# Gated cross-attention followed by a gated top-2 mixture-of-experts layer

A Trainium2 kernel in raw Bass, and a series of changes to it. Each change is traced through the code, then its result is given.

The kernel handles the 64 batches as 32 pairs, each of four 128-row query tiles, in a software pipeline whose first two rounds are written out as `first_round` and `second_round`. During the fill it projects the first `FILL_BLOCKS` blocks of 128 context rows into keys and values; later blocks are taken one per pair through `block_of`. PE does all matrix products and transposes into named PSUM banks, ACT and DVE copy results out as a high part and a remainder, Pool computes the inverse square roots and part of the elementwise work, and SP moves data. Each engine runs its own program in order. Only counting semaphores order the engines against each other, many of them wrapped in `Signal`, which turns a pair and a step into a count.

## The inputs

The reference program's inputs, by name, type and shape:

~~~text
x: float32 [64, 256, 256]
ctx_1024: float32 [64, 77, 256]
g_xattn: float32 [1]
g_ffn: float32 [1]
L0_xattn_Wq: float32 [256, 256]
L0_xattn_Wkv: float32 [256, 512]
L0_xattn_Wfc: float32 [256, 256]
L0_xattn_fc_b: float32 [256]
L0_xattn_qn_w: float32 [64]
L0_xattn_kn_w: float32 [64]
L0_ffn_Wr: float32 [8, 256]
L0_ffn_We: float32 [8, 256, 256]
~~~

## The kernel

This version passes the check below. Parts that the changes do not touch are left out, as marked.

~~~python
from contextlib import ExitStack
import concourse.bass as bass
from concourse import mybir
F32 = mybir.dt.float32
F32R = mybir.dt.float32r
BF16 = mybir.dt.bfloat16
ALU = mybir.AluOpType
ACT = mybir.ActivationFunctionType
AX = mybir.AxisListType
P = 128
B, LQ, D = 64, 256, 256
LK = 77
H, DH = 4, 64
E, TOPK = 8, 2
CAP = int(LQ * TOPK / E * 1.5) + 1
EPS = 1e-5
KC = D // P
BP = 2
PAIRS = B // BP
SUB = LQ // P
T = BP * SUB
TOK = T * P
HK = H * LK
PC = -(-HK // P)
CTX_ROWS = B * LK
BLOCKS = -(-CTX_ROWS // P)
LOAD = 4
V_HELD = 3
K_HELD = 3
CTX_HELD = 2 * LOAD
FILL_BLOCKS = 13
SPLIT_TERMS = ((0, 0), (0, 1), (1, 0))
BIG = 3.0e38
V_BLOCKS = ((0, 0), (1, 0), (1, 1), (2, 1))
def v_pieces():
    for h in range(H):
        row = h * LK
# ... lines 38 to 47 left out
class Signal:
    def __init__(self, sem, per_pair, unit=1):
        self.sem, self.per_pair, self.unit = sem, per_pair, unit
    def at(self, pair, k=None):
        return (pair.n * self.per_pair + (self.per_pair if k is None else k)) * self.unit
    def before(self, pair, back=1):
        n = pair.n - (back - 1)
        if isinstance(n, int):
            n = max(n, 0)
        return n * (self.per_pair * self.unit)
def build(nc, x, ctx_in, g_xattn, g_ffn, Wq, Wkv, Wfc, fc_b, qn_w, kn_w, Wr, We, out):
    es = ExitStack()
    with es:
        def sb(name, shape, dt=F32):
            return es.enter_context(nc.sbuf_tensor(name, shape, dt))
        def bank(name):
            return es.enter_context(nc.psum_tensor(name, [P, 512], F32))
        def sem(name):
            return es.enter_context(nc.semaphore(name))
        def sig(name, per_pair, unit=1):
            return Signal(sem(name), per_pair, unit)
# ... lines 69 to 71 left out
        kT_d = nc.dram_tensor("kT_rows", (P, KC, CTX_ROWS), F32, kind="Internal").ap()
        v_d = nc.dram_tensor("v_rows", (CTX_ROWS, 2, D), F32, kind="Internal").ap()
# ... lines 74 to 156 left out
        lgT_ps = bkC[0:2 * E, :]
        lg_ps = bkC[:, 0:T * 2 * E].rearrange("p (t a e) -> p t a e", a=2, e=E)
        pos_ps = bkC[:, T * 2 * E:T * 3 * E]
        front_banks = [bkA, bkB]
        front_banks_in_fill = [bkM[0], bkM[1]]
        kv_banks_in_fill = [bkD, bkE, bkM[0], bkM[1]]
        s_bank = [bkA, bkB, bkD, bkE]
        o_bank = [bkF, bkC]
        fc_bank = [bkA, bkB]
        x2T_bank = [bkF, bkC]
        ROUTE_HALF, GAP_STEP, ROUTE_STEPS = 7, 9, 14
        w_in = sem("w_in")
        stage_in = [sem(f"stage_in{n}") for n in range(6)]
# ... lines 170 to 196 left out
        V_PIECES = list(v_pieces())
# ... lines 198 to 202 left out
        q_ss_done = sig("q_ss_done", SUB)
        qT_ps = sig("qT_ps", SUB)
        qT_done = sig("qT_done", SUB)
        q_ve_done = sig("q_ve_done", SUB)
        q_r_done = sig("q_r_done", SUB)
        s_ps = sig("s_ps", T)
        s_max_done = sig("s_max_done", T)
        s_bias_done = sig("s_bias_done", T)
        exp_done = sig("exp_done", T)
        p_inv_done = sig("p_inv_done", T)
        probs_done = sig("probs_done", T)
        pT_ps = sig("pT_ps", T)
        pT_hi = sig("pT_hi", T)
        pT_lo = sig("pT_lo", T)
# ... lines 217 to 235 left out
        GATE_STEPS = 8
        gate_chain = sig("gate_chain", GATE_STEPS)
        pos_done = sig("pos_done", 1)
        CH = T * E // 2
# ... lines 240 to 255 left out
        FRONT_WEIGHTS = 4
        UNGATED = 2
        STAGE0_USERS = 3
        SLOTS = T * E // 2
        def block_rows(c):
            return min(P, CTX_ROWS - c * P)
# ... lines 262 to 277 left out
        def kv_bank_user_before(c):
            same = [b for b in range(c) if kv_bank_of(b) == kv_bank_of(c)]
            return same[-1] if same else None
        def ctx_rows_of(c):
            return ctx_sb[:, c % CTX_HELD] if in_fill(c) else ctx_late[:, c % 2]
        def block_of(f):
            c = FILL_BLOCKS - 1 + f.n
            return c if 1 <= f.n and c < BLOCKS else None
        def last_block(f):
            return ((f.n + 1) * BP * LK - 1) // P
        TWO_BANKS, SCORE_BLOCK = 8, 10
        HI_AT = {1: 1, 6: 2, 7: 3}
        LN1_STATS, LN1_SHIFT, LN1_ROWS = 1, 2, 2
        def p_chunks(t):
            return s_bank[t][:, 0:PC * P].rearrange("p (c q) -> p c q", c=PC)
        def o_half(b):
            return o_bank[b][:].rearrange("p (m q) -> p m q", m=KC)
        def front_bank(f, i):
            return (front_banks_in_fill if f.n == 1 else front_banks)[i]
        def qT_half(f, i):
# ... lines 298 to 303 left out
        ZEROS, BIAS_G, SETUP_V = 3, 4, 5
# ... lines 305 to 307 left out
        LEAD = 2
# ... lines 309 to 311 left out
        def pipeline(engine, fill, step):
            def pair(n):
                return Pair(0, n) if n < PAIRS else None
            fill()
# ... lines 316 to 319 left out
        def _(sp):
            def load(pair):
                for used in (xb_done, xn1_done):
                    sp.wait_ge(used.sem, used.before(pair, 2))
                    sp.sem_inc(waits_alone, 1)
                sp.dma_start(x_sb[:, pair.parity].rearrange("p (b s) d -> p b (s d)", b=BP),
                             x_v[pair.n]).then_inc(x_in[pair.parity], 16)
            def load_weights(ns):
                for n in ns:
                    view, src = weights[n][0:2]
                    if n == len(weights) - 1:
                        sp.wait_ge(stage_used, STAGE0_USERS)
                    if src.shape[-1] == E:
                        with nc.allow_non_contiguous_dma("router weights, once"):
                            for k in range(KC):
                                sp.dma_start(view[:, k], src[:, k]).then_inc(stage_in[n], 16)
                    else:
                        sp.dma_start(view, src).then_inc(stage_in[n], 16)
            def load_ctx(g):
                if g > 1:
# ... lines 340 to 347 left out
            def load_late(c):
                sp.wait_ge(cT_ps, c - 1)
                sp.sem_inc(waits_alone, 1)
                rows = block_rows(c)
                sp.dma_start(ctx_late[0:rows, c % 2], ctx_rows[c * P:c * P + rows]).then_inc(ctx_late_in[c % 2], 16)
            load_weights([0])
            load_ctx(0)
            load(Pair(0, 0))
            with nc.allow_non_contiguous_dma("small one-time loads"):
                for dst, src in ((tanh_g[:, 0:1], g_xattn.partition_broadcast(P)),
                                 (tanh_g[:, 1:2], g_ffn.partition_broadcast(P)),
                                 (bias_bc[:], fc_b.partition_broadcast(P)),
                                 (qk_w[0:DH, 0:1], qn_w.rearrange("(d o) -> d o", o=1)),
                                 (qk_w[DH:P, 0:1], qn_w.rearrange("(d o) -> d o", o=1)),
# ... lines 362 to 446 left out
        def _(pool):
# ... lines 448 to 462 left out
            def ln1(f):
                pool.wait_ge(var1_done.sem, var1_done.at(f))
                pool.wait_ge(xn1_done.sem, xn1_done.before(f))
                pow_m_half(rstd1[:], ve1[:], T, P).then_inc(rstd1_done.sem, 1)
# ... lines 467 to 471 left out
            def ln2(p):
                pool.wait_ge(var2_done.sem, var2_done.at(p))
                pool.wait_ge(xn2_done.sem, xn2_done.before(p))
                pow_m_half(rstd2[:], ve2[:], T, P).then_inc(rstd2_done.sem, 1)
            def k_rsqrt(c):
                rows, at = block_rows(c), c % 2
                pool.wait_ge(k_ss_done, c + 1)
                nc.gpsimd.tensor_scalar(k_ve[0:rows, at], k_ss[0:rows, at], 1.0 / DH, EPS, ALU.mult, ALU.add
                                        ).then_inc(k_ve_done, 1)
                pool.wait_ge(k_ve_done, c + 1)
                if c > 1:
                    pool.wait_ge(kn_done, c - 1)
                pow_m_half(k_r[0:rows, at], k_ve[0:rows, at], H, rows).then_inc(k_r_done, 1)
            def q_rsqrt(f, i):
                pool.wait_ge(q_ve_done.sem, q_ve_done.at(f, i + 1))
                half = slice(i * SUB * H, (i + 1) * SUB * H)
                pow_m_half(q_r[:].rearrange("p t h -> p (t h)")[:, half], q_ve[:, half], SUB * H, P
                           ).then_inc(q_r_done.sem, 1)
# ... lines 490 to 494 left out
            def finish_tile(m, t):
                o, a = a_out[:, t % 2], a_sum[:, t % 2]
                for i in range(1, 4):
                    if i == 1:
                        pool.wait_ge(a_ready.sem, a_ready.at(m, 2 * t + 1))
                        pool.wait_ge(y_done[(t + 2) % T].sem, tile_before_last(m, t))
                    else:
                        pool.wait_ge(a_ready.sem, a_ready.at(m, 2 * t + 2))
                        pool.wait_ge(a_summed.sem, a_summed.at(m, 3 * t + i - 1))
                    nc.gpsimd.tensor_tensor(a, o[:, 0] if i == 1 else a, o[:, i], ALU.add
                                            ).then_inc(a_summed.sem, 1)
                pool.wait_ge(v_added.sem, v_added.at(m, 4 * (t + 1)))
                pool.wait_ge(a_summed.sem, a_summed.at(m, 3 * t + 3))
                pool.wait_ge(y_out[t // SUB].sem, y_out[t // SUB].before(m))
                nc.gpsimd.tensor_tensor(y[:, t], a, acc_v[:, t], ALU.add).then_inc(y_done[t].sem, 1)
# ... lines 510 to 529 left out
                    normalise(f, 2)
                    normalise(f, 3)
                if m:
                    finish_tile(m, 2)
                    finish_tile(m, 3)
            def first_round(f, g):
                k_rsqrt(0)
                k_rsqrt(1)
                ln1(f)
                k_rsqrt(2)
                k_rsqrt(3)
                q_rsqrt(f, 0)
                k_rsqrt(4)
                q_rsqrt(f, 1)
                for c in range(5, SCORE_BLOCK):
                    k_rsqrt(c)
                ln1(g)
                for t in range(T):
                    if SCORE_BLOCK + t < FILL_BLOCKS:
                        k_rsqrt(SCORE_BLOCK + t)
                    normalise(f, t)
                for t in range(T):
                    make_xb(f, t)
            def second_round(p, f):
                ln2(p)
                q_rsqrt(f, 0)
                if block_of(f):
                    k_rsqrt(block_of(f))
                q_rsqrt(f, 1)
                for t in range(T):
                    make_xb(f, t)
                for t in range(T):
                    normalise(f, t)
            def fill():
                first_round(Pair(0, 0), Pair(0, 1))
# ... lines 565 to 569 left out
        def _(act):
            def gates():
                act.wait_ge(w_in, 16 * 7)
                nc.scalar.activation(tanh_g[:], tanh_g[:], ACT.Tanh).then_inc(tanh_ready, 1)
                act.wait_ge(tanh_ready, 1)
            def weights_hi(ns):
                for n in ns:
                    view, src, scale, w = weights[n]
                    act.wait_ge(stage_in[n], 16 * (KC if src.shape[-1] == E else 1))
                    if scale is None:
                        nc.scalar.activation(w[:, 0], view, ACT.Copy).then_inc(hi_ready, 1)
                    else:
                        nc.scalar.activation(w[:, 0], view, ACT.Copy, scale=scale).then_inc(hi_ready, 1)
            def copy(dst, src, **kw):
                return nc.scalar.activation(dst, src, ACT.Copy, **kw)
            def ln1(f):
                act.wait_ge(shift1_done.sem, shift1_done.at(f))
                act.wait_ge(xT_ps.sem, xT_ps.before(f))
                act.wait_ge(qT_ps.sem, qT_ps.before(f))
                for t in range(T):
                    nc.scalar.activation(xn1[:, t], x_sb[:, f.parity, t], ACT.Identity,
                                         scale=rstd1[:, t:t + 1], bias=shift1[:, t:t + 1]
                                         ).then_inc(xn1_done.sem, 1)
            def ln2(p):
                act.wait_ge(shift2_done.sem, shift2_done.at(p))
                act.wait_ge(x2T_ps.sem, x2T_ps.before(p))
                for t in range(T):
                    nc.scalar.activation(xn2[:, t], x1[:, p.parity, t], ACT.Identity,
                                         scale=rstd2[:, t:t + 1], bias=shift2[:, t:t + 1]
                                         ).then_inc(xn2_done.sem, 1)
            def ctx_hi(c):
                rows, at = block_rows(c), c % 2
                act.wait_ge(cT_ps, c + 1)
                if c > 1:
                    act.wait_ge(kv_ps, c - 1)
                copy(cT[:, at, 0, :, 0:rows],
                     cT_psum(c)[:, :, 0:rows]).then_inc(cT_hi, 1)
            def kv(c):
                rows = block_rows(c)
                bank = kv_bank(c)[0:rows]
                act.wait_ge(kv_ps, c + 1)
                if c > 2:
                    act.wait_ge(kT_ps, c - 2)
                nc.scalar.activation(k_sq[0:rows, c % 3], bank[:, 0:D], ACT.Square).then_inc(k_sq_done, 1)
                if c >= V_HELD:
                    act.wait_ge(v_stored[c % V_HELD], stored(c - V_HELD, V_HELD))
                copy(v_nat[0:rows, c % V_HELD, 0], bank[:, D:2 * D]).then_inc(v_hi, 1)
            def kT_part(c):
                rows = block_rows(c)
                act.wait_ge(kT_ps, c + 1)
                if c >= K_HELD:
                    act.wait_ge(kT_stored[c % K_HELD], stored(c - K_HELD, K_HELD))
                copy(kT_sb[:, c % K_HELD, :, 0:rows],
                     kT_psum(c)[:, :, 0:rows],
                     scale=qk_w[:, 2:3]).then_inc(kT_copied, 1)
            def contexts(blocks):
                for i in blocks:
                    if i + 1 < FILL_BLOCKS:
                        ctx_hi(i + 1)
                    if i == 2:
                        act.wait_ge(setup_v, SETUP_V)
                    if i >= 2:
                        kT_part(i - 2)
                    if i < FILL_BLOCKS:
                        kv(i)
                    if i in HI_AT:
                        weights_hi([HI_AT[i]])
            def xT_part(f, k):
                act.wait_ge(xT_ps.sem, xT_ps.at(f, k + 1))
                act.wait_ge(q_ps.sem, q_ps.before(f))
                copy(xT[:, 0, k], front_bank(f, k)[:]).then_inc(xT_hi.sem, 1)
            def q(f, i):
                act.wait_ge(q_ps.sem, q_ps.at(f, i + 1))
                act.wait_ge(q_ss_done.sem, q_ss_done.before(f))
                nc.scalar.activation(q_sq[:, i], front_bank(f, i)[:], ACT.Square).then_inc(q_sq_done.sem, 1)
                act.wait_ge(xT_ps.sem, xT_ps.at(f))
                copy(q_nat[:, 2 * i:2 * i + 2], front_bank(f, i)[:].rearrange("p (t d) -> p t d", d=D)
                     ).then_inc(q_nat_done.sem, 1)
            def q_part(f, i):
                act.wait_ge(qT_ps.sem, qT_ps.at(f, i + 1))
                act.wait_ge(s_ps.sem, s_ps.before(f))
                copy(qT[:, :, i * LQ:(i + 1) * LQ], qT_half(f, i)).then_inc(qT_done.sem, 1)
            def exps(f, t):
                act.wait_ge(s_bias_done.sem, s_bias_done.at(f, t + 1))
                if t == 0:
                    act.wait_ge(pT_ps.sem, pT_ps.before(f))
                for h in range(H):
                    ins = nc.scalar.activation(probs[:, t, h * LK:(h + 1) * LK],
                                               s_bank[t][:, h * LK:(h + 1) * LK], ACT.Exp,
                                               scale=q_r[:, t, h:h + 1], bias=s_bias[:, t, h:h + 1],
                                               accum_out=p_sum[:, t, h:h + 1])
                ins.then_inc(exp_done.sem, 1)
            def pT_part(f, t):
                act.wait_ge(pT_ps.sem, pT_ps.at(f, t + 1))
                act.wait_ge(o_ps.sem, o_ps.before(f))
                copy(pT[:, 0, t // SUB, :, t % SUB], p_chunks(t)).then_inc(pT_hi.sem, 1)
            def o_part(f, b):
                act.wait_ge(o_ps.sem, o_ps.at(f, b + 1))
                act.wait_ge(fc_ps.sem, fc_ps.before(f))
                copy(oT[:, 0, :, b * LQ:(b + 1) * LQ], o_half(b)).then_inc(o_hi.sem, 1)
            def x2T_part(p, k):
                act.wait_ge(x2T_ps.sem, x2T_ps.at(p, k + 1))
                act.wait_ge(moe_ps.sem, moe_ps.before(p, 2))
                act.wait_ge(lg_done.sem, lg_done.before(p, 2))
                copy(x2T[:, p.parity, 0, k], x2T_bank[k][:]).then_inc(x2T_hi.sem, 1)
# ... lines 675 to 678 left out
            def router_exp(p):
                act.wait_ge(top2.sem, top2.at(p, GAP_STEP))
                act.wait_ge(gate_chain.sem, gate_chain.before(p))
                nc.scalar.activation(egap[:], gap[:], ACT.Exp).then_inc(egap_done.sem, 1)
            def experts(m, c):
                t = c // (E // 2)
# ... lines 685 to 762 left out
                    if f:
                        o_part(f, 0)
            def first_round(f, g):
                ctx_hi(0)
                weights_hi([0])
                gates()
                contexts(range(0, 3))
                ln1(f)
                xT_part(f, 0)
                xT_part(f, 1)
                contexts(range(3, 4))
                q(f, 0)
                contexts(range(4, 5))
                q(f, 1)
                q_part(f, 0)
                contexts(range(5, 6))
                q_part(f, 1)
                contexts(range(6, SCORE_BLOCK))
                ln1(g)
                for t in range(T):
                    exps(f, t)
                    contexts(range(SCORE_BLOCK + t, SCORE_BLOCK + t + 1))
                contexts(range(SCORE_BLOCK + T, FILL_BLOCKS + 2))
                for t in range(T):
                    pT_part(f, t)
                xT_part(g, 0)
                xT_part(g, 1)
                o_part(f, 0)
            def second_round(p, f):
                o_part(p, 1)
                if block_of(f):
                    ctx_hi(block_of(f))
                q(f, 0)
                if block_of(f):
                    kv(block_of(f))
                weights_hi([FRONT_WEIGHTS, FRONT_WEIGHTS + 1])
                q(f, 1)
                q_part(f, 0)
                ln2(p)
                if block_of(f):
                    kT_part(block_of(f))
                q_part(f, 1)
                x2T_part(p, 0)
                x2T_part(p, 1)
                exps(f, 0)
                logits(p)
                exps(f, 1)
                exps(f, 2)
# ... lines 811 to 824 left out
        def _(dve):
            dve.memset(kd[:].rearrange("p b c d e -> p (b c d e)"), 0.0).then_inc(setup_v, 1)
            dve.memset(vf[:].bitcast(F32).rearrange("p a b c -> p (a b c)"), 0.0).then_inc(setup_v, 1)
            dve.memset(probs[:, :, HK:PC * P], 0.0).then_inc(setup_v, 1)
            def gated_constants():
                dve.wait_ge(tanh_ready, 1)
# ... lines 831 to 835 left out
            def weights_lo(ns):
                for n in ns:
                    view, _, scale, w = weights[n]
                    dve.wait_ge(hi_ready, n + 1)
                    if scale is None:
                        nc.vector.tensor_tensor(w[:, 1], view, w[:, 0].bitcast(F32), ALU.subtract
                                                ).then_inc(stage_used, 1)
                    else:
                        nc.vector.scalar_tensor_tensor(out=w[:, 1], in0=view, scalar=scale,
                                                       in1=w[:, 0].bitcast(F32), op0=ALU.mult,
                                                       op1=ALU.subtract).then_inc(stage_used, 1)
            def expert_lo(k, ep):
                dve.wait_ge(hi_ready, FRONT_WEIGHTS + k + 1)
                pair = slice(ep * 2 * D, (ep + 1) * 2 * D)
                nc.vector.scalar_tensor_tensor(out=we[:, 1, k, pair], in0=stage[:, 1 - k, pair],
                                               scalar=tanh_g[:, 1:2], in1=we[:, 0, k, pair].bitcast(F32),
                                               op0=ALU.mult, op1=ALU.subtract).then_inc(stage_used, 1)
            def lo(dst, src, hi):
                return nc.vector.tensor_tensor(dst, src, hi.bitcast(F32), ALU.subtract)
            def layernorm_stats(pair, src, stats, mv, ve, stats_done, var_done, tiles):
                for t in tiles:
                    nc.vector.bn_stats(stats[:, t], src[:, t]).then_inc(stats_done.sem, 1)
                for t in tiles:
                    dve.wait_ge(stats_done.sem, stats_done.at(pair, t + 1))
                    dve.sem_inc(waits_alone, 1)
                    nc.vector.bn_aggr(mv[:, t], stats[:, t]).then_inc(var_done.sem, 1)
                if tiles[-1] == T - 1:
                    dve.wait_ge(var_done.sem, var_done.at(pair, T))
                    nc.vector.tensor_scalar(ve[:], mv[:, :, 1], EPS, None, ALU.add).then_inc(var_done.sem, 1)
            def ln1(f):
                dve.wait_ge(x_in[f.parity], 16 * f.half + 16)
                dve.wait_ge(xn1_done.sem, xn1_done.before(f))
                layernorm_stats(f, x_sb[:, f.parity], stats1, mv1, ve1, stats1_done, var1_done, range(T))
            def shift(mv, rstd, dst):
                return nc.vector.scalar_tensor_tensor(out=dst, in0=mv[:, :, 0], scalar=-1.0, in1=rstd[:],
                                                      op0=ALU.mult, op1=ALU.mult)
            def ln1_shift(f):
                dve.wait_ge(rstd1_done.sem, rstd1_done.at(f))
                shift(mv1, rstd1, shift1[:]).then_inc(shift1_done.sem, 1)
            def ln2_shift(p):
                dve.wait_ge(rstd2_done.sem, rstd2_done.at(p))
                shift(mv2, rstd2, shift2[:]).then_inc(shift2_done.sem, 1)
# ... lines 878 to 895 left out
            def kv(c):
                rows = block_rows(c)
                dve.wait_ge(k_sq_done, c + 1)
                if c > 1:
                    dve.wait_ge(k_ve_done, c - 1)
                nc.vector.tensor_reduce(k_ss[0:rows, c % 2], k_sq[0:rows, c % 3].rearrange("k (h d) -> k h d", d=DH),
                                        AX.X, ALU.add).then_inc(k_ss_done, 1)
                dve.wait_ge(v_hi, c + 1)
                v = v_nat[0:rows, c % V_HELD]
                lo(v[:, 1], kv_bank(c)[0:rows, D:2 * D], v[:, 0]).then_inc(v_lo, 1)
            def k_scale(c):
                rows = block_rows(c)
                dve.wait_ge(k_r_done, c + 1)
                nc.vector.tensor_tensor(
                    kn[0:rows, c % 3].rearrange("k (h d) -> k h d", d=DH),
                    kv_bank(c)[0:rows, 0:D].rearrange("k (h d) -> k h d", d=DH),
                    k_r[0:rows, c % 2].unsqueeze(2).to_broadcast([rows, H, DH]), ALU.mult).then_inc(kn_done, 1)
            def contexts(blocks):
                for i in blocks:
                    if i + 1 < FILL_BLOCKS:
                        ctx_lo(i + 1)
                    if 1 <= i < FILL_BLOCKS + 1:
                        k_scale(i - 1)
                    if i < FILL_BLOCKS:
                        kv(i)
                    if i in HI_AT:
                        weights_lo([HI_AT[i]])
            def xT_part(f, k):
                dve.wait_ge(xT_hi.sem, xT_hi.at(f, k + 1))
                lo(xT[:, 1, k], front_bank(f, k)[:], xT[:, 0, k]).then_inc(xT_lo.sem, 1)
            def q_sums(f, i):
                dve.wait_ge(q_sq_done.sem, q_sq_done.at(f, i + 1))
                dve.wait_ge(q_ve_done.sem, q_ve_done.before(f))
                nc.vector.tensor_reduce(q_ss[:, i * SUB * H:(i + 1) * SUB * H],
                                        q_sq[:, i].rearrange("p (g d) -> p g d", d=DH), AX.X, ALU.add
                                        ).then_inc(q_ss_done.sem, 1)
            def q_mean(f, i):
                dve.wait_ge(q_ss_done.sem, q_ss_done.at(f, i + 1))
                dve.wait_ge(q_r_done.sem, q_r_done.before(f))
                dve.wait_ge(exp_done.sem, exp_done.before(f))
                half = slice(i * SUB * H, (i + 1) * SUB * H)
                nc.vector.tensor_scalar(q_ve[:, half], q_ss[:, half], 1.0 / DH, EPS, ALU.mult, ALU.add
                                        ).then_inc(q_ve_done.sem, 1)
            def row_max(f, t):
                dve.wait_ge(s_ps.sem, s_ps.at(f, t + 1))
                dve.wait_ge(exp_done.sem, exp_done.before(f))
                nc.vector.tensor_reduce(s_max[:, t], s_bank[t][:, 0:HK].rearrange("p (h k) -> p h k", k=LK),
                                        AX.X, ALU.max).then_inc(s_max_done.sem, 1)
                dve.wait_ge(s_max_done.sem, s_max_done.at(f, t + 1))
                dve.wait_ge(q_r_done.sem, q_r_done.at(f, t // SUB + 1))
                nc.vector.scalar_tensor_tensor(out=s_bias[:, t], in0=s_max[:, t], scalar=-1.0, in1=q_r[:, t],
                                               op0=ALU.mult, op1=ALU.mult).then_inc(s_bias_done.sem, 1)
            def inverse(f, t):
                dve.wait_ge(exp_done.sem, exp_done.at(f, t + 1))
                nc.vector.reciprocal(p_inv[:, t], p_sum[:, t]).then_inc(p_inv_done.sem, 1)
            def pT_part(f, t):
                dve.wait_ge(pT_hi.sem, pT_hi.at(f, t + 1))
                lo(pT[:, 1, t // SUB, :, t % SUB], p_chunks(t), pT[:, 0, t // SUB, :, t % SUB]
                   ).then_inc(pT_lo.sem, 1)
            def o_part(f, b):
                dve.wait_ge(o_hi.sem, o_hi.at(f, b + 1))
                batch = slice(b * LQ, (b + 1) * LQ)
                lo(oT[:, 1, :, batch], o_half(b), oT[:, 0, :, batch]).then_inc(o_lo.sem, 1)
            def x2T_part(p, k):
                dve.wait_ge(x2T_hi.sem, x2T_hi.at(p, k + 1))
                lo(x2T[:, p.parity, 1, k], x2T_bank[k][:], x2T[:, p.parity, 0, k]).then_inc(x2T_lo.sem, 1)
# ... lines 962 to 1046 left out
            def slot(k, m, p, f):
# ... lines 1048 to 1088 left out
                if k == 9:
                    if f:
                        row_max(f, 0)
                    if p:
                        route(p, 0)
                    if f:
                        row_max(f, 1)
                        row_max(f, 2)
                        inverse(f, 0)
                if k == 10:
                    chunk(k, m, p)
                    if f:
                        row_max(f, 3)
                        inverse(f, 1)
                if k == 11:
                    if p:
                        route(p, 1)
                    if f:
                        inverse(f, 2)
# ... lines 1108 to 1119 left out
                        pT_part(f, 2)
                        pT_part(f, 3)
                    chunk(k, m, p)
                    if f:
                        o_part(f, 0)
            def first_round(f, g):
                weights_lo([0])
                ctx_lo(0)
                gated_constants()
                contexts(range(0, 2))
                ln1(f)
                contexts(range(2, 3))
                ln1_shift(f)
                xT_part(f, 0)
                xT_part(f, 1)
                contexts(range(3, 4))
                q_sums(f, 0)
                q_mean(f, 0)
                contexts(range(4, 5))
                q_sums(f, 1)
                q_mean(f, 1)
                contexts(range(5, SCORE_BLOCK))
                ln1(g)
                row_max(f, 0)
                ln1_shift(g)
                contexts(range(SCORE_BLOCK, SCORE_BLOCK + 1))
                for t in range(1, T):
                    row_max(f, t)
                    contexts(range(SCORE_BLOCK + t, SCORE_BLOCK + t + 1))
                    inverse(f, t - 1)
                contexts(range(SCORE_BLOCK + T, FILL_BLOCKS + 1))
                inverse(f, T - 1)
                for t in range(T):
                    pT_part(f, t)
                xT_part(g, 0)
                xT_part(g, 1)
                o_part(f, 0)
            def second_round(p, f):
# ... lines 1158 to 1165 left out
                residual(p, 1)
                if block_of(f):
                    k_scale(block_of(f))
                q_sums(f, 1)
                q_mean(f, 1)
                ln2_shift(p)
                for ep in range(E // 2):
                    expert_lo(0, ep)
                expert_lo(1, 0)
                expert_lo(1, 1)
                x2T_part(p, 0)
                x2T_part(p, 1)
                row_max(f, 0)
                expert_lo(1, 2)
                expert_lo(1, 3)
                for t in range(1, T):
                    row_max(f, t)
                inverse(f, 0)
                route(p, 0)
                inverse(f, 1)
                route(p, 1)
                inverse(f, 2)
                inverse(f, 3)
# ... lines 1189 to 1202 left out
        def _(pe):
            pe.wait_ge(const_ready, 4 + E + 3)
            def moe(m, c):
                t, ep = c // (E // 2), c % (E // 2)
                if c == 0:
                    pe.wait_ge(stage_used, FRONT_WEIGHTS + KC * (E // 2))
                    pe.wait_ge(x2T_lo.sem, x2T_lo.at(m))
                if c % 2 == 0:
# ... lines 1211 to 1214 left out
                product(bkM[c % 2][:], [
                    ([lhs[:, a, k, t * P:(t + 1) * P] for a in range(2)],
                     [we[:, a, k, ep * 512:(ep + 1) * 512] for a in range(2)]) for k in range(KC)]).then_inc(moe_ps.sem, 1)
            def fc(p, i):
                pe.wait_ge(o_lo.sem, o_lo.at(p, i + 1))
                for t in range(2 * i, 2 * i + 2):
                    mm = product(fc_bank[i][:, (t % 2) * D:(t % 2 + 1) * D], [
                        ([oT[:, a, m, t * P:(t + 1) * P] for a in range(2)],
                         [wfc[:, a, m] for a in range(2)]) for m in range(KC)])
                mm.then_inc(fc_ps.sem, 1)
            def ctx_transpose(c):
                rows = block_rows(c)
                if in_fill(c):
                    if c % LOAD == 0:
                        pe.wait_ge(ctx_in_sem[c // LOAD % 2], 16 * (c // LOAD // 2 + 1))
                    if c > 1:
                        pe.wait_ge(cT_lo, c - 1)
                else:
                    pe.wait_ge(ctx_late_in[c % 2], 16 * ((c - FILL_BLOCKS) // 2 + 1))
                    pe.wait_ge(pT_lo.sem, pT_lo.at(Pair(0, c - FILL_BLOCKS)))
                for k in range(KC):
                    tr = pe.transpose(cT_psum(c)[:, k, 0:rows], ctx_rows_of(c)[0:rows, k * P:(k + 1) * P],
                                      ident[0:rows, 0:rows])
                tr.then_inc(cT_ps, 1)
            def kv(c):
                rows, at = block_rows(c), c % 2
                pe.wait_ge(cT_lo, c + 1)
                other = kv_bank_user_before(c)
                if other is not None:
                    pe.wait_ge(kT_copied, other + 1)
                product(kv_bank(c)[0:rows, :], [
                    ([cT[:, at, a, k, 0:rows] for a in range(2)],
                     [wkv[:, a, k] for a in range(2)]) for k in range(KC)]).then_inc(kv_ps, 1)
            def k_transpose(c):
                rows = block_rows(c)
                pe.wait_ge(kn_done, c + 1)
                pe.wait_ge(v_lo, c + 1)
                for m in range(KC):
                    tr = pe.transpose(kT_psum(c)[:, m, 0:rows], kn[0:rows, c % 3, m * P:(m + 1) * P],
                                      ident[0:rows, 0:rows])
                tr.then_inc(kT_ps, 1)
            def contexts(blocks):
                for i in blocks:
                    if i + 1 < FILL_BLOCKS:
                        ctx_transpose(i + 1)
                    if 2 <= i < FILL_BLOCKS + 2:
                        k_transpose(i - 2)
                    if i < FILL_BLOCKS:
                        kv(i)
            def x_transpose(f):
                pe.wait_ge(xn1_done.sem, xn1_done.at(f))
                if f.n != 1:
                    pe.wait_ge(x1_done.sem, x1_done.before(f))
                for k in range(KC):
                    for t in range(T):
                        tr = pe.transpose(front_bank(f, k)[:, t * P:(t + 1) * P], xn1[:, t, k * P:(k + 1) * P],
                                          ident[:])
                    tr.then_inc(xT_ps.sem, 1)
            def q(f, i):
                pe.wait_ge(xT_lo.sem, xT_lo.at(f))
                for t in range(2 * i, 2 * i + 2):
                    mm = product(front_bank(f, i)[:, (t % 2) * D:(t % 2 + 1) * D], [
                        ([xT[:, a, k, t * P:(t + 1) * P] for a in range(2)],
                         [wq[:, a, k] for a in range(2)]) for k in range(KC)])
                mm.then_inc(q_ps.sem, 1)
            def q_transpose(f, i):
                pe.wait_ge(q_nat_done.sem, q_nat_done.at(f, i + 1))
                pe.wait_ge(q_sq_done.sem, q_sq_done.at(f, i + 1))
                for m in range(KC):
                    for j in range(SUB):
                        tr = pe.transpose(qT_half(f, i)[:, m, j * P:(j + 1) * P],
                                          q_nat[:, 2 * i + j, m * P:(m + 1) * P], ident[:])
                tr.then_inc(qT_ps.sem, 1)
            def scores(f, t):
                if t == 2 and block_of(f):
                    pe.wait_ge(v_lo, block_of(f) + 1)
                if t == 3 and block_of(f):
                    pe.wait_ge(kT_copied, block_of(f) + 1)
                pe.wait_ge(kd_in.sem, kd_in.at(f))
                pe.wait_ge(qT_done.sem, qT_done.at(f, 1 if t == 0 else SUB))
                for m in range(KC):
                    mm = pe.matmul(s_bank[t][:, m * 2 * LK:(m + 1) * 2 * LK], qT[:, m, t * P:(t + 1) * P],
                                   kd[:, t // SUB, m].rearrange("p j k -> p (j k)"), start=True, stop=True)
                mm.then_inc(s_ps.sem, 1)
            def p_transpose(f, t):
                pe.wait_ge(probs_done.sem, probs_done.at(f, t + 1))
                for c in range(PC):
                    tr = pe.transpose(s_bank[t][:, c * P:(c + 1) * P], probs[:, t, c * P:(c + 1) * P], ident[:])
                tr.then_inc(pT_ps.sem, 1)
            def attend(f, m, b, p):
                if m == 0:
                    pe.wait_ge(v_put.sem, v_put.at(f))
                    pe.wait_ge(pT_lo.sem, pT_lo.at(f, SUB * (b + 1)))
# ... lines 1308 to 1315 left out
                if m == KC - 1:
                    mm.then_inc(o_ps.sem, 1)
            def x2_transpose(p, k):
                pe.wait_ge(xn2_done.sem, xn2_done.at(p))
                pe.wait_ge(o_lo.sem, o_lo.at(p))
                for t in range(T):
                    tr = pe.transpose(x2T_bank[k][:, t * P:(t + 1) * P], xn2[:, t, k * P:(k + 1) * P],
                                      ident[:])
                tr.then_inc(x2T_ps.sem, 1)
            def logits(p):
                pe.wait_ge(x2T_lo.sem, x2T_lo.at(p))
                for k in range(KC):
                    for a in range(2):
                        mm = pe.matmul(lgT_ps, wr[:, k].rearrange("p a e -> p (a e)"), x2T[:, p.parity, a, k],
                                       start=(k == 0 and a == 0), stop=(k == KC - 1 and a == 1))
                mm.then_inc(lgT_ready.sem, 1)
            def logits_transpose(p):
                pe.wait_ge(lgT_copied.sem, lgT_copied.at(p))
# ... lines 1334 to 1338 left out
            def positions(p):
# ... lines 1340 to 1343 left out
                pe.matmul(pos_ps[:, BP * E:], upto[:], mk[:, 0], start=True, stop=False)
                pe.matmul(pos_ps[:, BP * E:], before[:], mk[:, 1], start=False, stop=True).then_inc(pos_done.sem, 1)
            def slot(k, m, p, f):
                pair, c = chunk_of(k, m, p)
# ... lines 1348 to 1371 left out
                        q_transpose(f, 1)
                    if p:
                        logits(p)
                if k == 8:
                    if f:
                        scores(f, 0)
                    if p:
                        logits_transpose(p)
                if k == 9 and f:
                    scores(f, 1)
                    scores(f, 2)
                    scores(f, 3)
                if k == 13:
                    if p:
                        positions(p)
                    if f:
# ... lines 1388 to 1396 left out
                    attend(f, 0, 1, p)
                    attend(f, 1, 1, p)
            def first_round(f, g):
                for _ in range(17):
                    pe.matmul(bkA[:, 0:P], ident[:], ident[:], start=True, stop=True)
                ctx_transpose(0)
                pe.wait_ge(stage_used, 1)
                contexts(range(0, 3))
                x_transpose(f)
                contexts(range(3, 4))
                pe.wait_ge(stage_used, UNGATED)
                q(f, 0)
                contexts(range(4, 5))
                q(f, 1)
                q_transpose(f, 0)
                contexts(range(5, 6))
                q_transpose(f, 1)
                contexts(range(6, SCORE_BLOCK))
                pe.wait_ge(kT_copied, TWO_BANKS - 2)
                for t in range(T):
                    scores(f, t)
                contexts(range(SCORE_BLOCK, FILL_BLOCKS + 2))
                pe.wait_ge(kT_copied, FILL_BLOCKS)
                x_transpose(g)
                pe.wait_ge(setup_v, ZEROS)
                for t in range(T):
                    p_transpose(f, t)
                for b in range(BP):
                    attend(f, 0, b, None)
                    attend(f, 1, b, None)
                if block_of(g):
                    ctx_transpose(block_of(g))
            def second_round(p, f):
                q(f, 0)
                if block_of(f):
                    kv(block_of(f))
                pe.wait_ge(stage_used, FRONT_WEIGHTS)
                fc(p, 0)
                fc(p, 1)
                q(f, 1)
                q_transpose(f, 0)
                if block_of(f):
                    k_transpose(block_of(f))
                q_transpose(f, 1)
                x2_transpose(p, 0)
                x2_transpose(p, 1)
                scores(f, 0)
                logits(p)
                for t in range(1, T):
                    scores(f, t)
                logits_transpose(p)
                moe(p, 0)
                moe(p, 1)
                for t in range(T):
                    p_transpose(f, t)
# ... lines 1452 to 1462 left out
INPUTS = ["x", "ctx_1024", "g_xattn", "g_ffn", "L0_xattn_Wq", "L0_xattn_Wkv", "L0_xattn_Wfc",
          "L0_xattn_fc_b", "L0_xattn_qn_w", "L0_xattn_kn_w", "L0_ffn_Wr", "L0_ffn_We"]
def kernel(**inputs):
# ... lines 1466 to 1470 left out
    for name in INPUTS:
        a = np.ascontiguousarray(inputs[name])
        arrays[f"in_{name}"] = a
        args.append(nc.dram_tensor(f"in_{name}", a.shape, mybir.dt.from_np(a.dtype), kind="ExternalInput").ap())
    out = nc.dram_tensor("out", (B, LQ, D), F32, kind="ExternalOutput").ap()
# ... lines 1476 to 1479 left out
~~~

## The check

Each version is built for the chip and then run in the instruction-level simulator with its race detector on. The run must end, and the outputs must be finite and agree with the reference within bounds. A version can fail by a data race (a PSUM bank conflict among them), a semaphore race, a deadlock, NaN or inf, wrong values, a read of memory that it has not written, or a refusal by the build. The simulator fills memory that was never written with NaN and refuses most reads of bytes that still belong to an earlier tile.

## Change 1, to the kernel above

~~~diff
--- before.py
+++ after.py
@@ -28,7 +28,7 @@
 V_HELD = 3
 K_HELD = 3
 CTX_HELD = 2 * LOAD
-FILL_BLOCKS = 13
+FILL_BLOCKS = 10
 SPLIT_TERMS = ((0, 0), (0, 1), (1, 0))
 BIG = 3.0e38
 V_BLOCKS = ((0, 0), (1, 0), (1, 1), (2, 1))
@@ -286,8 +286,8 @@
         def last_block(f):
             return ((f.n + 1) * BP * LK - 1) // P
         TWO_BANKS, SCORE_BLOCK = 8, 10
-        HI_AT = {1: 1, 6: 2, 7: 3}
-        LN1_STATS, LN1_SHIFT, LN1_ROWS = 1, 2, 2
+        HI_AT = {1: 1, 3: 2, 4: 3}
+        EXPERT_HI_AT = {5 + ep: (0, ep) for ep in range(E // 2)}
         def p_chunks(t):
             return s_bank[t][:, 0:PC * P].rearrange("p (c q) -> p c q", c=PC)
         def o_half(b):
@@ -351,8 +351,8 @@
                 rows = block_rows(c)
                 sp.dma_start(ctx_late[0:rows, c % 2], ctx_rows[c * P:c * P + rows]).then_inc(ctx_late_in[c % 2], 16)
             load_weights([0])
+            load(Pair(0, 0))
             load_ctx(0)
-            load(Pair(0, 0))
             with nc.allow_non_contiguous_dma("small one-time loads"):
                 for dst, src in ((tanh_g[:, 0:1], g_xattn.partition_broadcast(P)),
                                  (tanh_g[:, 1:2], g_ffn.partition_broadcast(P)),
@@ -533,11 +533,9 @@
                     finish_tile(m, 2)
                     finish_tile(m, 3)
             def first_round(f, g):
-                k_rsqrt(0)
-                k_rsqrt(1)
                 ln1(f)
-                k_rsqrt(2)
-                k_rsqrt(3)
+                for c in range(0, 4):
+                    k_rsqrt(c)
                 q_rsqrt(f, 0)
                 k_rsqrt(4)
                 q_rsqrt(f, 1)
@@ -1123,13 +1121,12 @@
                     if f:
                         o_part(f, 0)
             def first_round(f, g):
+                ln1(f)
                 weights_lo([0])
+                ln1_shift(f)
                 ctx_lo(0)
                 gated_constants()
-                contexts(range(0, 2))
-                ln1(f)
-                contexts(range(2, 3))
-                ln1_shift(f)
+                contexts(range(0, 3))
                 xT_part(f, 0)
                 xT_part(f, 1)
                 contexts(range(3, 4))
@@ -1169,8 +1166,6 @@
                 q_sums(f, 1)
                 q_mean(f, 1)
                 ln2_shift(p)
-                for ep in range(E // 2):
-                    expert_lo(0, ep)
                 expert_lo(1, 0)
                 expert_lo(1, 1)
                 x2T_part(p, 0)
@@ -1238,6 +1233,8 @@
                 tr.then_inc(cT_ps, 1)
             def kv(c):
                 rows, at = block_rows(c), c % 2
+                if c == 0:
+                    pe.wait_ge(stage_used, 1)
                 pe.wait_ge(cT_lo, c + 1)
                 other = kv_bank_user_before(c)
                 if other is not None:
@@ -1400,7 +1397,6 @@
                 for _ in range(17):
                     pe.matmul(bkA[:, 0:P], ident[:], ident[:], start=True, stop=True)
                 ctx_transpose(0)
-                pe.wait_ge(stage_used, 1)
                 contexts(range(0, 3))
                 x_transpose(f)
                 contexts(range(3, 4))
@@ -1435,9 +1431,9 @@
                 fc(p, 1)
                 q(f, 1)
                 q_transpose(f, 0)
+                q_transpose(f, 1)
                 if block_of(f):
                     k_transpose(block_of(f))
-                q_transpose(f, 1)
                 x2_transpose(p, 0)
                 x2_transpose(p, 1)
                 scores(f, 0)
~~~

The change cuts `FILL_BLOCKS` to 10, moves weight splits and layer-norm work earlier, removes the `expert_lo(0, ep)` loop, and reorders PE's start-up wait and transposes. Two things are to be checked: whether each `kT_part` that ACT's `contexts` reaches has its `k_transpose` issued without needing later ACT work, and whether `stage_used` still reaches the count `moe` awaits with `we[:, 1, 0]` written.

In `first_round` PE's `contexts` ends at `range(SCORE_BLOCK, FILL_BLOCKS + 2)`, now steps 10 and 11, so its last transpose is `k_transpose(9)` and `kT_ps` stops at 10. Block 10 is `block_of(f)` for `n` 1, and its `k_transpose` stands in PE's `second_round`. ACT's `contexts` tests only `i >= 2`, and its loop over `T` passes steps 10 to 13. After `exps(f, 2)`, step 12 calls `kT_part(10)`, which waits for `kT_ps` 11.

ACT therefore never issues `exps(f, 3)`, and `exp_done` stays at 3. DVE's `inverse(f, 3)` waits for 4, Pool's `normalise(f, 3)` has no reciprocal, and PE's `p_transpose(f, 3)` waits for `probs_done` 4. That wait stands ahead of `k_transpose(10)`, so the circle closes.

`weights_lo` adds four to `stage_used` and `expert_lo(1, ep)` adds four, making 8. `moe` awaits `FRONT_WEIGHTS + KC * (E // 2)`, which is 12, and no `expert_lo(0, ep)` call writes `we[:, 1, 0]`. This second fault is met later, since `moe` belongs to `second_round`.

Verdict: it deadlocks.

Result: the version deadlocked.

~~~text
DeadlockException: Deadlock detected!
simulate(): machine quiescent with 22 timeline(s) still parked — deadlock:
  core 0 I-16783: parked on DeviceAcquire { device: Engine { engine: PE, component: WAIT_STAGE }, role: OTHER, parts: DeviceParts { mask: 65535, mode: 0 } }
  core 0 I-16783: parked on SemWait { wait: SyncWait { sync_type: semaphore, id: 164, ant_name: Some("probs_done"), wait_mode: sem_ge_imm, wait_value: Some(4), wait_reg: None }, receive_overhead_ns: 29 }
  core 0 I-16784: parked on DeviceAcquire { device: Engine { engine: PE, component: WAIT_STAGE }, role: OTHER, parts: DeviceParts { mask: 65535, mode: 0 } }
  core 0 I-16785: parked on DeviceAcquire { device: Engine { engine: PE, component: WAIT_STAGE }, role: OTHER, parts: DeviceParts { mask: 65535, mode: 0 } }
[cut]
~~~

## Change 2, to the kernel above

~~~diff
--- before.py
+++ after.py
@@ -28,7 +28,7 @@
 V_HELD = 3
 K_HELD = 3
 CTX_HELD = 2 * LOAD
-FILL_BLOCKS = 13
+FILL_BLOCKS = 10
 SPLIT_TERMS = ((0, 0), (0, 1), (1, 0))
 BIG = 3.0e38
 V_BLOCKS = ((0, 0), (1, 0), (1, 1), (2, 1))
@@ -286,8 +286,8 @@
         def last_block(f):
             return ((f.n + 1) * BP * LK - 1) // P
         TWO_BANKS, SCORE_BLOCK = 8, 10
-        HI_AT = {1: 1, 6: 2, 7: 3}
-        LN1_STATS, LN1_SHIFT, LN1_ROWS = 1, 2, 2
+        HI_AT = {1: 1, 3: 2, 4: 3}
+        EXPERT_HI_AT = {5 + ep: (0, ep) for ep in range(E // 2)}
         def p_chunks(t):
             return s_bank[t][:, 0:PC * P].rearrange("p (c q) -> p c q", c=PC)
         def o_half(b):
@@ -351,8 +351,8 @@
                 rows = block_rows(c)
                 sp.dma_start(ctx_late[0:rows, c % 2], ctx_rows[c * P:c * P + rows]).then_inc(ctx_late_in[c % 2], 16)
             load_weights([0])
+            load(Pair(0, 0))
             load_ctx(0)
-            load(Pair(0, 0))
             with nc.allow_non_contiguous_dma("small one-time loads"):
                 for dst, src in ((tanh_g[:, 0:1], g_xattn.partition_broadcast(P)),
                                  (tanh_g[:, 1:2], g_ffn.partition_broadcast(P)),
@@ -533,28 +533,24 @@
                     finish_tile(m, 2)
                     finish_tile(m, 3)
             def first_round(f, g):
-                k_rsqrt(0)
-                k_rsqrt(1)
                 ln1(f)
-                k_rsqrt(2)
-                k_rsqrt(3)
+                for c in range(0, 4):
+                    k_rsqrt(c)
                 q_rsqrt(f, 0)
                 k_rsqrt(4)
                 q_rsqrt(f, 1)
-                for c in range(5, SCORE_BLOCK):
+                for c in range(5, FILL_BLOCKS):
                     k_rsqrt(c)
                 ln1(g)
                 for t in range(T):
-                    if SCORE_BLOCK + t < FILL_BLOCKS:
-                        k_rsqrt(SCORE_BLOCK + t)
                     normalise(f, t)
                 for t in range(T):
                     make_xb(f, t)
             def second_round(p, f):
-                ln2(p)
                 q_rsqrt(f, 0)
                 if block_of(f):
                     k_rsqrt(block_of(f))
+                ln2(p)
                 q_rsqrt(f, 1)
                 for t in range(T):
                     make_xb(f, t)
@@ -622,18 +618,25 @@
                 copy(kT_sb[:, c % K_HELD, :, 0:rows],
                      kT_psum(c)[:, :, 0:rows],
                      scale=qk_w[:, 2:3]).then_inc(kT_copied, 1)
+            def expert_hi(k, ep):
+                act.wait_ge(stage_in[FRONT_WEIGHTS + k], 16)
+                pair = slice(ep * 2 * D, (ep + 1) * 2 * D)
+                nc.scalar.activation(we[:, 0, k, pair], stage[:, 1 - k, pair], ACT.Copy, scale=tanh_g[:, 1:2]
+                                     ).then_inc(hi_ready, 1)
             def contexts(blocks):
                 for i in blocks:
                     if i + 1 < FILL_BLOCKS:
                         ctx_hi(i + 1)
                     if i == 2:
                         act.wait_ge(setup_v, SETUP_V)
-                    if i >= 2:
+                    if 2 <= i < FILL_BLOCKS + 2:
                         kT_part(i - 2)
                     if i < FILL_BLOCKS:
                         kv(i)
                     if i in HI_AT:
                         weights_hi([HI_AT[i]])
+                    if i in EXPERT_HI_AT:
+                        expert_hi(*EXPERT_HI_AT[i])
             def xT_part(f, k):
                 act.wait_ge(xT_ps.sem, xT_ps.at(f, k + 1))
                 act.wait_ge(q_ps.sem, q_ps.before(f))
@@ -766,8 +769,9 @@
                 ctx_hi(0)
                 weights_hi([0])
                 gates()
-                contexts(range(0, 3))
+                contexts(range(0, 1))
                 ln1(f)
+                contexts(range(1, 3))
                 xT_part(f, 0)
                 xT_part(f, 1)
                 contexts(range(3, 4))
@@ -795,13 +799,13 @@
                 q(f, 0)
                 if block_of(f):
                     kv(block_of(f))
-                weights_hi([FRONT_WEIGHTS, FRONT_WEIGHTS + 1])
+                weights_hi([FRONT_WEIGHTS + 1])
                 q(f, 1)
                 q_part(f, 0)
                 ln2(p)
+                q_part(f, 1)
                 if block_of(f):
                     kT_part(block_of(f))
-                q_part(f, 1)
                 x2T_part(p, 0)
                 x2T_part(p, 1)
                 exps(f, 0)
@@ -845,7 +849,7 @@
                                                        in1=w[:, 0].bitcast(F32), op0=ALU.mult,
                                                        op1=ALU.subtract).then_inc(stage_used, 1)
             def expert_lo(k, ep):
-                dve.wait_ge(hi_ready, FRONT_WEIGHTS + k + 1)
+                dve.wait_ge(hi_ready, FRONT_WEIGHTS + (E // 2 if k else ep) + 1)
                 pair = slice(ep * 2 * D, (ep + 1) * 2 * D)
                 nc.vector.scalar_tensor_tensor(out=we[:, 1, k, pair], in0=stage[:, 1 - k, pair],
                                                scalar=tanh_g[:, 1:2], in1=we[:, 0, k, pair].bitcast(F32),
@@ -920,6 +924,8 @@
                         kv(i)
                     if i in HI_AT:
                         weights_lo([HI_AT[i]])
+                    if i in EXPERT_HI_AT:
+                        expert_lo(*EXPERT_HI_AT[i])
             def xT_part(f, k):
                 dve.wait_ge(xT_hi.sem, xT_hi.at(f, k + 1))
                 lo(xT[:, 1, k], front_bank(f, k)[:], xT[:, 0, k]).then_inc(xT_lo.sem, 1)
@@ -1123,13 +1129,12 @@
                     if f:
                         o_part(f, 0)
             def first_round(f, g):
+                ln1(f)
                 weights_lo([0])
+                ln1_shift(f)
                 ctx_lo(0)
                 gated_constants()
-                contexts(range(0, 2))
-                ln1(f)
-                contexts(range(2, 3))
-                ln1_shift(f)
+                contexts(range(0, 3))
                 xT_part(f, 0)
                 xT_part(f, 1)
                 contexts(range(3, 4))
@@ -1169,8 +1174,6 @@
                 q_sums(f, 1)
                 q_mean(f, 1)
                 ln2_shift(p)
-                for ep in range(E // 2):
-                    expert_lo(0, ep)
                 expert_lo(1, 0)
                 expert_lo(1, 1)
                 x2T_part(p, 0)
~~~

The change cuts `FILL_BLOCKS` to 10, splits the first expert weight half in 512-column slices inside the fill through `EXPERT_HI_AT`, and moves layer-norm work earlier. Two things are to be checked: whether each `hi_ready` count awaited by `expert_lo` implies the matching `we[:, 0]` slice is written, and whether every fill-time `kT_part` and `k_rsqrt` has a producer under the new block bounds.

ACT raises `hi_ready` to 1 with `weights_hi([0])`, to 4 with the `HI_AT` steps 1, 3 and 4, and to 5 through 8 with `expert_hi(0, ep)` at steps 5 to 8. `expert_lo(0, ep)` awaits `FRONT_WEIGHTS + ep + 1`, again 5 to 8, so each count is the one attached to that 512-column slice. `weights_hi([FRONT_WEIGHTS + 1])` makes 9, which `expert_lo(1, ep)` awaits. `stage_used` gains 4, 4 and 4, the 12 that `moe` awaits.

ACT's `kT_part` runs under `2 <= i < FILL_BLOCKS + 2`, so steps 12 and 13 do nothing and blocks 0 to 9 await `kT_ps` 1 to 10. PE's `contexts` has the same bound and ends with `k_transpose(9)`, fed by DVE's `k_scale(9)` at step 10. Pool calls `k_rsqrt` for 0 to 3, 4, and `range(5, FILL_BLOCKS)`; DVE's `kv(c)` supplies `k_ss_done` for the same ten blocks.

The earlier `ln1(f)` on ACT awaits `shift1_done`. DVE produces it before `ctx_lo(0)`, after Pool's first call, `ln1(f)`, and after `hi_ready` 1, which ACT has already raised. In `second_round` Pool's later `ln2(p)` feeds `ln2_shift(p)`, which DVE reaches after the `k_scale` that awaits Pool's `k_rsqrt`, and ACT's earlier `q_part(f, 1)` awaits PE transposes that need nothing from that block's `kT_part`. After the fill, the round of pair `n` projects block `n + 9`, and `last_block` of pair `n` is at most `n + 7`, so each pair's blocks are still projected in the fill or at least two pairs ahead.

Verdict: it passes the check.

Result: the version passed the check.

## Change 3, on top of change 2

~~~diff
--- before.py
+++ after.py
@@ -629,7 +629,7 @@
                         ctx_hi(i + 1)
                     if i == 2:
                         act.wait_ge(setup_v, SETUP_V)
-                    if 2 <= i < FILL_BLOCKS + 2:
+                    if i >= 2:
                         kT_part(i - 2)
                     if i < FILL_BLOCKS:
                         kv(i)
@@ -1241,6 +1241,8 @@
                 tr.then_inc(cT_ps, 1)
             def kv(c):
                 rows, at = block_rows(c), c % 2
+                if c == 0:
+                    pe.wait_ge(stage_used, 1)
                 pe.wait_ge(cT_lo, c + 1)
                 other = kv_bank_user_before(c)
                 if other is not None:
@@ -1403,7 +1405,6 @@
                 for _ in range(17):
                     pe.matmul(bkA[:, 0:P], ident[:], ident[:], start=True, stop=True)
                 ctx_transpose(0)
-                pe.wait_ge(stage_used, 1)
                 contexts(range(0, 3))
                 x_transpose(f)
                 contexts(range(3, 4))
@@ -1438,9 +1439,9 @@
                 fc(p, 1)
                 q(f, 1)
                 q_transpose(f, 0)
+                q_transpose(f, 1)
                 if block_of(f):
                     k_transpose(block_of(f))
-                q_transpose(f, 1)
                 x2_transpose(p, 0)
                 x2_transpose(p, 1)
                 scores(f, 0)
~~~

The change rewrites the condition on `kT_part` in ACT's `contexts`, moves PE's first `stage_used` wait into `kv(0)`, and puts `q_transpose(f, 1)` before `k_transpose`. Two things are to be checked: whether every `kT_ps` count awaited by ACT in the first round is reached without later ACT work, and whether PE's new transpose order agrees with ACT's order of `q_part` and `kT_part`.

ACT's loop over `T` calls `contexts` for steps 10 to 13 whatever `FILL_BLOCKS` is. With `if i >= 2:` alone, steps 10 and 11 take `kT_part(8)` and `kT_part(9)`, and step 12 takes `kT_part(10)`, which awaits `kT_ps` 11. PE's `contexts` keeps `2 <= i < FILL_BLOCKS + 2`, so `first_round` gives ten transposes and `kT_ps` 10. The eleventh is `k_transpose(block_of(f))` in `second_round`, where `block_of` gives 9 + 1.

Step 12 lies between `exps(f, 2)` and `exps(f, 3)`, so `exp_done` holds at 3. DVE stands at `inverse(f, 3)`, which needs 4, and Pool's fourth `normalise` lacks that reciprocal. PE passes its `kT_copied` wait for 10, then stands at `p_transpose(f, 3)` for `probs_done` 4, ahead of the transpose that ACT awaits. No engine can move.

In `second_round`, `q_transpose(f, 1)` awaits `q_nat_done` and `q_sq_done` from ACT's `q(f, 1)`, which precedes both `q_part(f, 1)` and `kT_part`, so the transpose order agrees. The wait inside `kv(0)` still precedes the first read of `wkv`.

Verdict: it deadlocks.

Result: the version deadlocked.

~~~text
DeadlockException: Deadlock detected!
simulate(): machine quiescent with 22 timeline(s) still parked — deadlock:
  core 0 I-16797: parked on DeviceAcquire { device: Engine { engine: PE, component: WAIT_STAGE }, role: OTHER, parts: DeviceParts { mask: 65535, mode: 0 } }
  core 0 I-16797: parked on SemWait { wait: SyncWait { sync_type: semaphore, id: 164, ant_name: Some("probs_done"), wait_mode: sem_ge_imm, wait_value: Some(4), wait_reg: None }, receive_overhead_ns: 29 }
  core 0 I-16798: parked on DeviceAcquire { device: Engine { engine: PE, component: WAIT_STAGE }, role: OTHER, parts: DeviceParts { mask: 65535, mode: 0 } }
  core 0 I-16799: parked on DeviceAcquire { device: Engine { engine: PE, component: WAIT_STAGE }, role: OTHER, parts: DeviceParts { mask: 65535, mode: 0 } }
[cut]
~~~

## Change 4, to the kernel above

~~~diff
--- before.py
+++ after.py
@@ -160,7 +160,7 @@
         front_banks = [bkA, bkB]
         front_banks_in_fill = [bkM[0], bkM[1]]
         kv_banks_in_fill = [bkD, bkE, bkM[0], bkM[1]]
-        s_bank = [bkA, bkB, bkD, bkE]
+        s_bank = [bkA, bkD, bkB, bkE]
         o_bank = [bkF, bkC]
         fc_bank = [bkA, bkB]
         x2T_bank = [bkF, bkC]
@@ -206,8 +206,8 @@
         q_ve_done = sig("q_ve_done", SUB)
         q_r_done = sig("q_r_done", SUB)
         s_ps = sig("s_ps", T)
-        s_max_done = sig("s_max_done", T)
-        s_bias_done = sig("s_bias_done", T)
+        s_max_done = sig("s_max_done", 2 * BP)
+        s_bias_done = sig("s_bias_done", BP)
         exp_done = sig("exp_done", T)
         p_inv_done = sig("p_inv_done", T)
         probs_done = sig("probs_done", T)
@@ -288,6 +288,9 @@
         TWO_BANKS, SCORE_BLOCK = 8, 10
         HI_AT = {1: 1, 6: 2, 7: 3}
         LN1_STATS, LN1_SHIFT, LN1_ROWS = 1, 2, 2
+        def head_scores(t, j):
+            cols = t % SUB * 2 * LK
+            return s_bank[t // SUB * SUB + j][:, cols:cols + 2 * LK].rearrange("p (m k) -> p m k", m=KC)
         def p_chunks(t):
             return s_bank[t][:, 0:PC * P].rearrange("p (c q) -> p c q", c=PC)
         def o_half(b):
@@ -650,12 +653,12 @@
                 act.wait_ge(s_ps.sem, s_ps.before(f))
                 copy(qT[:, :, i * LQ:(i + 1) * LQ], qT_half(f, i)).then_inc(qT_done.sem, 1)
             def exps(f, t):
-                act.wait_ge(s_bias_done.sem, s_bias_done.at(f, t + 1))
+                act.wait_ge(s_bias_done.sem, s_bias_done.at(f, t // SUB + 1))
                 if t == 0:
                     act.wait_ge(pT_ps.sem, pT_ps.before(f))
                 for h in range(H):
                     ins = nc.scalar.activation(probs[:, t, h * LK:(h + 1) * LK],
-                                               s_bank[t][:, h * LK:(h + 1) * LK], ACT.Exp,
+                                               head_scores(t, h % 2)[:, h // 2], ACT.Exp,
                                                scale=q_r[:, t, h:h + 1], bias=s_bias[:, t, h:h + 1],
                                                accum_out=p_sum[:, t, h:h + 1])
                 ins.then_inc(exp_done.sem, 1)
@@ -936,14 +939,18 @@
                 half = slice(i * SUB * H, (i + 1) * SUB * H)
                 nc.vector.tensor_scalar(q_ve[:, half], q_ss[:, half], 1.0 / DH, EPS, ALU.mult, ALU.add
                                         ).then_inc(q_ve_done.sem, 1)
-            def row_max(f, t):
-                dve.wait_ge(s_ps.sem, s_ps.at(f, t + 1))
+            def row_max(f, b):
+                dve.wait_ge(s_ps.sem, s_ps.at(f, SUB * (b + 1)))
                 dve.wait_ge(exp_done.sem, exp_done.before(f))
-                nc.vector.tensor_reduce(s_max[:, t], s_bank[t][:, 0:HK].rearrange("p (h k) -> p h k", k=LK),
-                                        AX.X, ALU.max).then_inc(s_max_done.sem, 1)
-                dve.wait_ge(s_max_done.sem, s_max_done.at(f, t + 1))
-                dve.wait_ge(q_r_done.sem, q_r_done.at(f, t // SUB + 1))
-                nc.vector.scalar_tensor_tensor(out=s_bias[:, t], in0=s_max[:, t], scalar=-1.0, in1=q_r[:, t],
+                ts = slice(b * SUB, (b + 1) * SUB)
+                for j in range(2):
+                    nc.vector.tensor_reduce(
+                        s_max[:, ts].rearrange("p t (m j) -> p j t m", j=2)[:, j],
+                        s_bank[b * SUB + j][:, 0:SUB * 2 * LK].rearrange("p (t m k) -> p t m k", t=SUB, m=KC),
+                        AX.X, ALU.max).then_inc(s_max_done.sem, 1)
+                dve.wait_ge(s_max_done.sem, s_max_done.at(f, 2 * (b + 1)))
+                dve.wait_ge(q_r_done.sem, q_r_done.at(f, b + 1))
+                nc.vector.scalar_tensor_tensor(out=s_bias[:, ts], in0=s_max[:, ts], scalar=-1.0, in1=q_r[:, ts],
                                                op0=ALU.mult, op1=ALU.mult).then_inc(s_bias_done.sem, 1)
             def inverse(f, t):
                 dve.wait_ge(exp_done.sem, exp_done.at(f, t + 1))
@@ -1093,12 +1100,10 @@
                         route(p, 0)
                     if f:
                         row_max(f, 1)
-                        row_max(f, 2)
                         inverse(f, 0)
                 if k == 10:
                     chunk(k, m, p)
                     if f:
-                        row_max(f, 3)
                         inverse(f, 1)
                 if k == 11:
                     if p:
@@ -1144,7 +1149,8 @@
                 ln1_shift(g)
                 contexts(range(SCORE_BLOCK, SCORE_BLOCK + 1))
                 for t in range(1, T):
-                    row_max(f, t)
+                    if t < BP:
+                        row_max(f, t)
                     contexts(range(SCORE_BLOCK + t, SCORE_BLOCK + t + 1))
                     inverse(f, t - 1)
                 contexts(range(SCORE_BLOCK + T, FILL_BLOCKS + 1))
@@ -1178,8 +1184,7 @@
                 row_max(f, 0)
                 expert_lo(1, 2)
                 expert_lo(1, 3)
-                for t in range(1, T):
-                    row_max(f, t)
+                row_max(f, 1)
                 inverse(f, 0)
                 route(p, 0)
                 inverse(f, 1)
@@ -1298,6 +1303,7 @@
                 mm.then_inc(s_ps.sem, 1)
             def p_transpose(f, t):
                 pe.wait_ge(probs_done.sem, probs_done.at(f, t + 1))
+                pe.wait_ge(exp_done.sem, exp_done.at(f, t // SUB * SUB + SUB))
                 for c in range(PC):
                     tr = pe.transpose(s_bank[t][:, c * P:(c + 1) * P], probs[:, t, c * P:(c + 1) * P], ident[:])
                 tr.then_inc(pT_ps.sem, 1)
@@ -1375,10 +1381,10 @@
                 if k == 8:
                     if f:
                         scores(f, 0)
+                        scores(f, 1)
                     if p:
                         logits_transpose(p)
                 if k == 9 and f:
-                    scores(f, 1)
                     scores(f, 2)
                     scores(f, 3)
                 if k == 13:
@@ -1441,8 +1447,9 @@
                 x2_transpose(p, 0)
                 x2_transpose(p, 1)
                 scores(f, 0)
+                scores(f, 1)
                 logits(p)
-                for t in range(1, T):
+                for t in range(SUB, T):
                     scores(f, t)
                 logits_transpose(p)
                 moe(p, 0)
~~~

The change reorders `s_bank`, makes `row_max` work per batch, and has `exps` read scores through `head_scores`, with signals and calls adjusted. Two things are to be checked: whether `scores` places each tile and head in the bank and columns that `head_scores` and `row_max` read, and whether `scores(f, 1)` writes `bkD` only after that bank's earlier readers finish, given the `v_lo` wait at `t == 2`.

`scores` still writes tile `t` into `s_bank[t]`, with chunk `m` at column `m * 2 * LK` and, inside it, head half `j` at `j * LK`. `head_scores(t, j)` reads `s_bank[t // SUB * SUB + j]` at column `t % SUB * 2 * LK + m * LK`, and `row_max` reads by the same map. For tile 0 and head 1, `m` is 0 and `j` is 1, so `exps` reads `s_bank[1]`, columns 0 to 76. There `scores(f, 1)` put tile 1, head 0. Writer and reader agree only where `t % SUB`, `m` and `j` are equal, which is two of the eight tile and head pairs of a batch. All 308 columns are written, so the softmax stays finite, but over the wrong scores.

In `first_round` the wait for `kT_copied` 6 precedes all four `scores`. In `second_round` PE's `k_transpose(block_of(f))` awaits `kn_done` and `v_lo` for that block ahead of `scores(f, 0)`, so writing `bkD` at `t == 1` does not pass those readers there. The attention weights are wrong for six of eight pairs, and the output with them.

Verdict: it gives wrong values.

Result: the version gave wrong values.

~~~text
output 0 (64, 256, 256): relative error 1.913e-01 (under 2e-2 is asked for); farthest at (33, 12, 94): 0.33728471398353577 for 1.9265007972717285
~~~
